# A change to a kernel

A Trainium2 kernel in raw Bass. Each change is traced through the code before it is run; then its result is given, and at the end why.

## The inputs

From the reference program:

~~~python
kernel_name = 'mk_lm_tower_d2_tok_ids768_r4_9f496f'
~~~

The reference program's inputs, by name, type and shape:

~~~text
x: int32 [4, 512]
L0_tok_tok_embed: float32 [50257, 768]
L0_tok_W1: float32 [192, 768]
L0_tok_b1: float32 [192]
L0_tok_W2: float32 [192, 192]
L0_tok_b2: float32 [192]
L0_attn_Wqkv: float32 [192, 576]
L0_attn_bqkv: float32 [576]
L0_attn_Wproj: float32 [192, 192]
L0_attn_bproj: float32 [192]
L0_attn_mean: float32 [192, 192]
L0_attn_logvar: float32 [192, 192]
L0_attn_mix_coef: float32 [192]
L0_ffn_ln1_w: float32 [192]
L0_ffn_ln1_b: float32 [192]
L0_ffn_ln2_w: float32 [192]
L0_ffn_ln2_b: float32 [192]
L0_ffn_attn_qkv_w: float32 [192, 576]
L0_ffn_attn_qkv_b: float32 [576]
L0_ffn_attn_proj_w: float32 [192, 192]
L0_ffn_attn_proj_b: float32 [192]
L0_ffn_w_g: float32 [192, 8]
L0_ffn_exp_fc_w: float32 [8, 192, 768]
L0_ffn_exp_fc_b: float32 [8, 1, 768]
L0_ffn_exp_proj_w: float32 [8, 768, 192]
L0_ffn_exp_proj_b: float32 [8, 1, 192]
L1_attn_Wq: float32 [192, 192]
L1_attn_bq: float32 [192]
L1_attn_Wk: float32 [192, 192]
L1_attn_bk: float32 [192]
L1_attn_Wv: float32 [192, 192]
L1_attn_bv: float32 [192]
L1_attn_Wo: float32 [192, 192]
L1_attn_bo: float32 [192]
L1_attn_lambda_q1: float32 [8]
L1_attn_lambda_k1: float32 [8]
L1_attn_lambda_q2: float32 [8]
L1_attn_lambda_k2: float32 [8]
L1_attn_subln_w: float32 [16]
L1_ffn_norm_scale: float32 [192]
L1_ffn_gate_w: float32 [16, 192]
L1_ffn_gate_b: float32 [16]
L1_ffn_mlp1_w: float32 [16, 768, 192]
L1_ffn_mlp1_b: float32 [16, 768]
L1_ffn_mlp2_w: float32 [16, 192, 384]
L1_ffn_mlp2_b: float32 [16, 192]
~~~

## The kernel

This version passes the check below. Parts that the changes do not touch are left out, as marked.

~~~python
from contextlib import ExitStack
import numpy as np
import concourse.bass as bass
from concourse import mybir
F32 = mybir.dt.float32
BF16 = mybir.dt.bfloat16
U32 = mybir.dt.uint32
I32 = mybir.dt.int32
ALU = mybir.AluOpType
ACT = mybir.ActivationFunctionType
AX = mybir.AxisListType
P = 128
B, S = 4, 512
N = B * S
# ... lines 15 to 18 left out
NH = 12
# ... lines 20 to 44 left out
def build_constants(nc, cx, sb, sem):
# ... lines 46 to 48 left out
    k["before"] = sb("before", [P, P], F32)
# ... lines 50 to 55 left out
    with nc.Block() as block:
        @block.gpsimd
        def _(pool):
# ... lines 59 to 63 left out
            def select(name, pattern, base, mult, op, fill):
# ... lines 65 to 67 left out
                return nc.gpsimd.affine_select(out=t, in_=t, pattern=pattern, compare_op=op, fill=fill, base=base,
                                               channel_multiplier=mult)
# ... lines 70 to 78 left out
def embed(nc, k, sem, d, h):
    FK = FRONT // P
    RING = 2
    with ExitStack() as cx:
        def sb(name, shape, dt=F32):
            return cx.enter_context(nc.sbuf_tensor(name, shape, dt))
        def ps(name, shape, dt=F32):
            return cx.enter_context(nc.psum_tensor(name, shape, dt))
# ... lines 87 to 102 left out
        with nc.Block() as block:
# ... lines 104 to 158 left out
            def _(act_):
                act_.wait_ge(weights_in, 64)
                for b in range(B):
                    for m in range(2):
# ... lines 163 to 165 left out
                        nc.scalar.activation(act[:, b % RING, m, :], hid[0:HC, m, :], ACT.Gelu, bias=b1[:, m:m + 1])\
# ... lines 167 to 186 left out
def normalise(nc, k, sem, tag, src, dst, dstT=None, gain=None, shift=None, rms=False, ahead=()):
    QT = NT // 4
    with ExitStack() as cx:
        def sb(name, shape, dt=F32):
            return cx.enter_context(nc.sbuf_tensor(tag + name, shape, dt))
# ... lines 192 to 198 left out
        slot = [cx.enter_context(nc.psum_tensor(f"{tag}slot{i}", [P, 512], F32)) for i in range(2)]
# ... lines 200 to 204 left out
        with nc.Block() as block:
# ... lines 206 to 212 left out
            def _(dve):
# ... lines 214 to 220 left out
                if rms:
                    link(dve, chain, n, nc.vector.tensor_tensor(root[:], mv[:, :, 0], mv[:, :, 0], ALU.mult))
# ... lines 223 to 230 left out
                for q in range(0, NT, QT):
                    for t in range(q, q + QT):
                        if rms:
                            last = nc.vector.tensor_scalar(dst[:, t, :], src[:, t, :], rstd[:, t:t + 1], None, ALU.mult)
                        else:
                            last = nc.vector.tensor_scalar(dst[:, t, :], src[:, t, :], mv[:, t, 0:1], rstd[:, t:t + 1],
                                                           ALU.subtract, ALU.mult)
                    part = dst[:, q:q + QT, :]
                    if gain is not None:
                        link(dve, chain, n, last)
                        last = nc.vector.tensor_tensor(part, part, gain_bc[:].unsqueeze(1).to_broadcast([P, QT, C]), ALU.mult)
                    if shift is not None:
                        link(dve, chain, n, last)
                        last = nc.vector.tensor_tensor(part, part, shift_bc[:].unsqueeze(1).to_broadcast([P, QT, C]), ALU.add)
# ... lines 245 to 256 left out
            def _(act):
# ... lines 258 to 263 left out
                for t in range(NT if dstT is not None else 0):
                    act.wait_ge(transposed, t + 1)
                    nc.scalar.activation(dstT[0:HC, :, t * P:(t + 1) * P],
                                         slot[t % 2][0:HC, 0:2 * P].rearrange("p (c t) -> p c t", c=2), ACT.Copy)\
                        .then_inc(moved, 1)
def project_qkv(nc, k, sem, tag, d, xT, q_pieces, k_pieces, vals, keys=None, guard=False):
    with ExitStack() as cx:
        def sb(name, shape, dt=F32):
            return cx.enter_context(nc.sbuf_tensor(tag + name, shape, dt))
# ... lines 273 to 280 left out
        slot = [cx.enter_context(nc.psum_tensor(f"{tag}slot{i}", [P, 512], F32)) for i in range(4)]
# ... lines 282 to 289 left out
        if keys is None:
            items += [("k", c, b) for c in range(2) for b in range(B)]
        splits = list(items)
        if keys is not None:
            items += [("key", i, 0) for i in range(6)]
        items += [("v", t, 0) for t in range(NT)]
        with nc.Block() as block:
            @block.sync
            def _(sp):
                loads = [(wq[:], d["Wq"]), (wk[:], d["Wk"]), (wv[:], d["Wv"]), (bq[:], d["bq"]), (bk[:], d["bk"]),
                         (bv[:], d["bv"].partition_broadcast(P))]
                if keys is not None:
# ... lines 302 to 319 left out
            def _(pe):
                pe.wait_ge(weights_in, 16 * (7 if keys is not None else 6))
# ... lines 322 to 344 left out
            def _(dve):
                cnt = [0]
                def lowest(n):
                    dve.wait_ge(mid_ready, n + 1)
                    nc.vector.tensor_tensor(piece[2][:, n % R, :], rest[:, n % R, :], piece[1][:, n % R, :], ALU.subtract)\
                        .then_inc(lo_ready, 1)
                dve.wait_ge(weights_in, 16 * (7 if keys is not None else 6))
                for n, (what, c, b) in enumerate(items):
                    if n == len(splits):
                        lowest(n - 1)
# ... lines 355 to 357 left out
                    if what == "v":
# ... lines 359 to 364 left out
                        continue
                    if what == "key":
                        nc.vector.tensor_scalar(keys[:, c // 2, (c % 2) * S:(c % 2 + 1) * S], src[:],
                                                bkp[:, c // 4:c // 4 + 1], None, ALU.add).then_inc(ring.free[n % 4], 1)
                        continue
# ... lines 370 to 374 left out
                    if n >= R:
                        dve.wait_ge(pieces_out[r], 48 * (n // R))
                    nc.vector.tensor_copy(piece[0][:, r, :], x[:, r, :]).then_inc(hi_ready, 1)
                    dve.wait_ge(hi_ready, n + 1)
                    nc.vector.tensor_tensor(rest[:, r, :], x[:, r, :], piece[0][:, r, :], ALU.subtract)\
                        .then_inc(rest_ready, 1)
                    if n >= 1:
                        lowest(n - 1)
            @block.scalar
            def _(act):
                def whole(n):
                    what, c, b = items[n]
                    ring.wait_ready(act, n)
                    if n >= R:
                        act.wait_ge(rest_ready, n - R + 1)
                    nc.scalar.activation(x[:, n % R, :], slot[n % 4][0:HC, :], ACT.Identity,
                                         bias=(bq if what == "q" else bk)[:, c:c + 1]).then_inc(ring.free[n % 4], 1)
                act.wait_ge(weights_in, 16 * (7 if keys is not None else 6))
                whole(0)
                for n in range(len(splits)):
                    r = n % R
                    if n + 1 < len(splits):
                        whole(n + 1)
                    act.wait_ge(rest_ready, n + 1)
                    if n >= R:
                        act.wait_ge(pieces_out[r], 48 * (n // R))
                    nc.scalar.activation(piece[1][:, r, :], rest[:, r, :], ACT.Copy).then_inc(mid_ready, 1)
def mixture_tables(nc, sem, d, tab):
    with ExitStack() as cx:
        def sb(name, shape, dt=F32):
            return cx.enter_context(nc.sbuf_tensor("mt_" + name, shape, dt))
        mean = sb("mean", [P, 2, C])
        logvar = sb("logvar", [P, 2, C])
        mix = sb("mix", [P, C])
        emix = sb("emix", [P, C])
        top, neg_top, esum, log_esum, off, half_log2 = (sb(x, [P, 1]) for x in (
            "top", "neg_top", "esum", "log_esum", "off", "half_log2"))
        loads, chain = sem("mt_loads"), sem("mt_chain")
        top_ready, exp_ready, log_ready, scale_ready = (sem("mt_" + x) for x in (
            "top_ready", "exp_ready", "log_ready", "scale_ready"))
        with nc.Block() as block:
            @block.sync
            def _(sp):
                for t, name in ((mean, "mix_mean"), (logvar, "mix_logvar")):
                    sp.dma_start(t[:, 0, :], d[name][0:P, :]).then_inc(loads, 16)
                    sp.dma_start(t[0:64, 1, :], d[name][P:C, :]).then_inc(loads, 16)
                    sp.dma_start(t[64:P, 1, :], d[name][P:C, :]).then_inc(loads, 16)
                sp.dma_start(mix[:], d["mix_coef"].partition_broadcast(P)).then_inc(loads, 16)
            @block.scalar
            def _(act):
                act.wait_ge(top_ready, 1)
                nc.scalar.activation(emix[:], mix[:], ACT.Exp, bias=neg_top[:], accum_out=esum[:]).then_inc(exp_ready, 1)
                nc.scalar.activation(tab[:, 0], logvar[:], ACT.Exp, scale=-0.5, bias=half_log2[:]).then_inc(scale_ready, 1)
                act.wait_ge(exp_ready, 1)
                nc.scalar.activation(log_esum[:], esum[:], ACT.Ln).then_inc(log_ready, 1)
            @block.vector
            def _(dve):
                cnt = [0]
                dve.wait_ge(loads, 16 * 7)
                nc.vector.memset(half_log2[:], float(-0.5 * np.log(2.0)))
                link(dve, chain, cnt, nc.vector.tensor_reduce(top[:], mix[:], axis=AX.X, op=ALU.max))
                nc.vector.tensor_scalar(neg_top[:], top[:], -1.0, None, ALU.mult).then_inc(top_ready, 1)
                dve.wait_ge(log_ready, 1)
                link(dve, chain, cnt, nc.vector.tensor_tensor(off[:], neg_top[:], log_esum[:], ALU.subtract))
                link(dve, chain, cnt, nc.vector.tensor_scalar(emix[:], mix[:], off[:], float(-0.5 * np.log(2.0 * np.pi)),
                                                              ALU.add, ALU.add))
                dve.wait_ge(scale_ready, 1)
                nc.vector.scalar_tensor_tensor(out=tab[:, 2], in0=logvar[:], scalar=-0.5,
                                               in1=emix[:].unsqueeze(1).to_broadcast([P, 2, C]), op0=ALU.mult, op1=ALU.add)
                nc.vector.scalar_tensor_tensor(out=tab[:, 1], in0=mean[:], scalar=-1.0, in1=tab[:, 0],
# ... lines 445 to 456 stand in the diff
    with ExitStack() as cx:
        def sb(name, shape, dt=F32):
            return cx.enter_context(nc.sbuf_tensor("mk_" + name, shape, dt))
        buf = sb("buf", [P, 2, G, W])
        neg_max = sb("neg_max", [P, 2, W])
# ... lines 462 to 467 stand in the diff
            "squared", "lowered", "off_dve", "off_pool", "exped", "summed"))
        dropped, alpha_ready, scaled_ready, total_ready = (sem("mk_" + x) for x in (
# ... lines 470 to 475 stand in the diff
            if isinstance(g, int) and g < by:
                ch, g = ch - 1, g + NG
            return None if ch < 0 or (ch == BLOCKS and isinstance(g, int)) or ch > BLOCKS else (ch, g - by)
        def each_group(engine, step):
            for ch in range(BLOCKS + 1):
                for g in range(2):
                    step(ch, g, g, ch * NG + g)
                if ch < BLOCKS:
                    with engine.Fori(1, NG // 2) as i:
                        for par in range(2):
                            step(ch, 2 * i + par, par, 2 * i + (ch * NG + par))
        def finish(engine, ops, ch):
            count = [4 * ch]
            engine.wait_ge(log_ready, ch + 1)
            link(engine, chain, count, ops.tensor_tensor(mixed[:], mixed[:], last_neg_max[:], ALU.subtract))
            if ch:
                engine.wait_ge(stored, 48 * ch)
            link(engine, chain, count, ops.tensor_copy(piece[0][:], mixed[:]))
            link(engine, chain, count, ops.tensor_tensor(mixed[:], mixed[:], piece[0][:], ALU.subtract))
            link(engine, chain, count, ops.tensor_copy(piece[1][:], mixed[:]))
            ops.tensor_tensor(piece[2][:], mixed[:], piece[1][:], ALU.subtract).then_inc(pieces_ready, 1)
# ... lines 497 to 574 stand in the diff
                finish(dve, nc.vector, BLOCKS - 1)
            @block.gpsimd
# ... lines 577 to 583 stand in the diff
                        nc.gpsimd.memset(drop[:], -HUGE).then_inc(dropped, 1)
                    else:
                        nc.gpsimd.tensor_tensor(drop[:], neg_max[:, par, :], neg_max[:, 1 - par, :], ALU.subtract)\
                            .then_inc(dropped, 1)
                    for j in range(D, G, PART):
                        part = buf[:, par, j:j + PART, :]
                        nc.gpsimd.tensor_tensor(part, part, neg_max[:, par, :].unsqueeze(1).to_broadcast([P, PART, W]),
                                                ALU.subtract).then_inc(off_pool, 1)
                for ch in range(BLOCKS):
                    group(ch, 0, 0)
                    group(ch, 1, 1)
                    if ch:
                        finish(pool, nc.gpsimd, ch - 1)
                    with pool.Fori(1, NG // 2) as i:
                        for par in range(2):
                            group(ch, 2 * i + par, par)
                    if ch:
                        pool.wait_ge(pieces_ready, ch)
                    nc.gpsimd.tensor_copy(last_neg_max[:], neg_max[:, 1, :]).then_inc(kept_ready, 1)
            @block.tensor
            def _(pe):
                def sums(ch, g, par, first=False, logged=False):
                    n = ch * NG + g
                    for j in range(G):
                        if j < D and j % PART == 0:
                            pe.wait_ge(exped, n * EXPS + j // PART + 1)
                        elif j >= D:
                            pe.wait_ge(exped, n * EXPS + D // PART + j - D + 1)
                        if j == 0 and not first:
                            pe.wait_ge(scaled_ready, n)
                            if logged:
                                pe.wait_ge(log_ready, ch)
                        for w in range(0, W, 512):
                            mm = nc.tensor.matmul(total[par][:, w:w + 512], k["ident"][:], buf[:, par, j, w:w + 512],
                                                  start=j == 0, stop=False)
                        if j % PART == PART - 1:
                            mm.then_inc(summed, 1)
                    pe.wait_ge(scaled_ready, n + 1)
                    for w in range(0, W, 512):
                        mm = nc.tensor.matmul(total[par][:, w:w + 512], k["ident"][:], scaled[:, w:w + 512],
                                              start=False, stop=True)
                    mm.then_inc(total_ready, 1)
                for ch in range(BLOCKS):
                    sums(ch, 0, 0, first=ch == 0)
                    sums(ch, 1, 1, logged=ch > 0)
                    with pe.Fori(1, NG // 2) as i:
                        sums(ch, 2 * i, 0)
                        sums(ch, 2 * i + 1, 1)
            @block.sync
            def _(sp):
                for ch in range(BLOCKS):
                    sp.wait_ge(pieces_ready, ch + 1)
                    for i in range(3):
                        if ch < 2:
                            sp.dma_start(k_pieces[i, 0:P, ch * W:(ch + 1) * W], piece[i][:]).then_inc(stored, 16)
                        else:
                            sp.dma_start(k_pieces[i, P:C, 0:W], piece[i][0:64, :]).then_inc(stored, 16)
                            sp.dma_start(k_pieces[i, P:C, W:N], piece[i][64:P, :]).then_inc(stored, 16)
                sp.wait_ge(stored, 48 * 4)
PAIRS = [(0, 0), (0, 1), (1, 0), (1, 1), (0, 2), (2, 0), (1, 2), (2, 1), (2, 2)]
ROWS = 96
def attend(nc, k, sem, tag, q_pieces, k_pieces, vals, yT, heads, scale, causal=False, sum_factor=1.0, neg_lambda=None):
    hd = C // heads
    subs = heads // NH
    GH = 4 * subs
    pairs = PAIRS[:6] if hd == HD else PAIRS
    U = NC4 * subs
    ES = 2 * subs * TPB
    LEAD = 2
    LOADS = 16 * 2 * len(pairs)
    GROUPS = [(s, kt) for s in range(subs) for kt in range(TPB)]
    HALF = len(GROUPS) // 2
    def step(c, maxima=True, before_last=True, last=True, norm=False, rows=True):
        todo = []
        def part(mx, groups, norm=False, rows=None):
            nonlocal todo
            todo += mx[:LEAD]
            mx = mx[LEAD:]
            if rows:
                todo.append(rows)
            for i, (back, xc, g) in enumerate(groups):
                todo += [("exp", (back, xc, *GROUPS[g], half, 2 * g + half)) for half in range(2)]
                share = -(-len(mx) // (len(groups) - i))
                todo += mx[:share // 2]
                if g > 0:
                    weigh(back, xc, g - 1)
                elif (back, xc) != (0, 0) or norm:
                    weigh(*((back, xc - 1) if xc else (back - 1, NC4 - 1)), len(GROUPS) - 1)
                if norm and i == 0:
                    todo.append(("gather", ()))
                if norm and i == 1:
                    todo += [("spread", (u,)) for u in range(U)]
                todo += mx[share // 2:share]
                mx = mx[share:]
            todo += mx
        def weigh(back, xc, g):
            nonlocal todo
            todo.append(("weigh", (back, xc, *GROUPS[g], g)))
            if GROUPS[g][1] == TPB - 1:
                todo.append(("copy", (back, xc, GROUPS[g][0])))
        mx = [("max", (c, l, qt)) for l in range(GH) for qt in range(TPB)] if maxima else []
        two, one = [(-1, 1), (-1, 2), (0, 0)][c], [(-1, 2), (0, 0), (0, 1)][c]
        part(mx[:len(mx) // 2], [(*two, g) for g in range(HALF, 2 * HALF)] if before_last else [],
             rows=("rows", (0, c - 1) if c else (-1, NC4 - 1)) if rows else None)
        part(mx[len(mx) // 2:], [(*one, g) for g in range(HALF)] if last else [], norm)
        if maxima:
            todo.append(("pieces", (c,)))
        if not last:
            if before_last:
                weigh(*two, len(GROUPS) - 1)
                todo += [("gather", ())] + [("spread", (u,)) for u in range(U)]
        return todo
# ... lines 696 to 701 left out
    first, n_first = numbered(step(0, before_last=False, last=False, rows=False) + step(1, before_last=False) + step(2))
    middle, n_middle = numbered(step(0) + step(1, norm=True) + step(2))
    after, _ = numbered(step(0, maxima=False) + step(1, maxima=False, last=False, rows=False))
    def base(b):
        return 0 if isinstance(b, int) and b == 0 else b * n_middle - (n_middle - n_first)
    def number_of(events, what, *args):
        return next(n for w, a_, n in events if w == what and a_ == args)
    def ge(eng, s, value):
        if not isinstance(value, int) or value > 0:
# ... lines 711 to 716 left out
    def exp_base(b, back, c):
        return 3 * b * ES + (3 * back + c) * ES
# ... lines 719 to 722 left out
    with ExitStack() as cx:
        def sb(name, shape, dt=F32):
            return cx.enter_context(nc.sbuf_tensor(tag + name, shape, dt))
# ... lines 726 to 738 left out
        exp_slot = [cx.enter_context(nc.psum_tensor(f"{tag}exp_slot{i}", [P, 2, S], F32)) for i in range(2)]
        dve_slot = [cx.enter_context(nc.psum_tensor(f"{tag}dve_slot{i}", [P, S], F32)) for i in range(2)]
        ctx = [cx.enter_context(nc.psum_tensor(f"{tag}ctx{i}", [P, S], F32)) for i in range(2)]
# ... lines 742 to 747 left out
        with nc.Block() as block:
            @block.sync
            def _(sp):
                def load(b, c):
                    if not isinstance(b, int) or b > 0:
# ... lines 753 to 785 left out
            def _(pool):
# ... lines 787 to 795 left out
                back = spread_sel[:].rearrange("p u (j e) -> p u j e", j=4)
                nc.gpsimd.affine_select(out=back, in_=back, pattern=[[-4, U], [-1, 4], [0, VP]], compare_op=ALU.not_equal,
# ... lines 798 to 809 left out
            def _(pe):
                def run(b, events):
                    for what, args, n in events:
# ... lines 813 to 844 left out
                        elif what == "exp":
                            back, c, s, kt, half, e = args
                            if e == 0:
                                pe.wait_ge(rows_in, 16 * (3 * b + (3 * back + c + 1)))
                            ge(pe, probs_ready, exp_base(b, back, c) + (e - 1))
# ... lines 850 to 858 left out
                        elif what == "weigh":
                            back, c, s, kt, i = args
                            u = c * subs + s
                            if kt == 0:
                                ge(pe, ctx_copied, b * U + (back * U + (u - 1 if u else 0)))
                            if (s, kt) == (0, 0):
                                pe.wait_ge(vb_ready, 3 * b + (3 * back + c + 1))
                            lo = q_from(kt)
                            for half in range(2):
                                e = 2 * i + half
                                pe.wait_ge(probs_ready, exp_base(b, back, c) + (e + 1))
# ... lines 870 to 877 left out
            def _(act):
                def run(b, events):
                    for what, args, n in events:
                        if what == "exp":
                            back, c, s, kt, half, e = args
                            lo = q_from(kt)
                            act.wait_ge(for_exp, exp_base(b, back, c) + (e + 1))
                            ge(act, probs_used, exp_base(b, back, c) + (e - 3))
                            nc.scalar.activation(pt[:, e % 4, :, lo:S], exp_slot[e % 2][:, :, lo:S], ACT.Exp, scale=scale)\
# ... lines 887 to 889 left out
            def _(dve):
                def run(b, events):
                    links = 0
                    def linked(ins, step):
# ... lines 894 to 896 left out
                        dve.wait_ge(chain, (3 * b + step) * 4 + links % 4 if links % 4 else (3 * b + step + 1) * 4)
                    for what, args, n in events:
# ... lines 899 to 904 left out
                        elif what == "pieces":
                            dve.wait_ge(emptied, base(b) + n)
                            c, = args
                            linked(nc.vector.tensor_scalar(top[:], top[:], -1.0, None, ALU.mult), c)
                            linked(nc.vector.tensor_copy(top_pieces[:, :, 0, :], top[:]), c)
                            linked(nc.vector.tensor_tensor(rest[:], top[:], top_pieces[:, :, 0, :], ALU.subtract), c)
                            linked(nc.vector.tensor_copy(top_pieces[:, :, 1, :], rest[:]), c)
                            nc.vector.tensor_tensor(top_pieces[:, :, 2, :], rest[:], top_pieces[:, :, 1, :], ALU.subtract)\
# ... lines 913 to 917 left out
                        elif what == "copy":
                            back, c, s = args
                            u = c * subs + s
                            dve.wait_ge(probs_used, exp_base(b, back, c) + (s + 1) * (ES // subs))
                            if events is middle and (back, c, s) == (0, 0, 0):
# ... lines 923 to 929 left out
                        elif what == "spread":
# ... lines 931 to 933 left out
                            if subs == 1:
                                nc.vector.tensor_tensor(out, ctx_sb[:, u, :], dve_slot[n % 2][:], ALU.mult).then_inc(emptied, 1)
                                continue
                            nc.vector.tensor_tensor(ctx_sb[:, u, :], ctx_sb[:, u, :], dve_slot[n % 2][:], ALU.mult)\
                                .then_inc(emptied, 1)
                            if s == 1:
                                dve.wait_ge(emptied, base(b) + (n + 1))
                                nc.vector.scalar_tensor_tensor(out=out, in0=ctx_sb[:, u, :], scalar=neg_lambda[:],
                                                               in1=ctx_sb[:, u - 1, :], op0=ALU.mult, op1=ALU.add)\
# ... lines 943 to 946 left out
def attention_lambda(nc, sem, d, neg_lambda, init):
    W = C // NH // 2
    with ExitStack() as cx:
        vecs = cx.enter_context(nc.sbuf_tensor("la_vecs", [P, 4, W], F32))
        prod = cx.enter_context(nc.sbuf_tensor("la_prod", [P, 2, W], F32))
        dots = cx.enter_context(nc.sbuf_tensor("la_dots", [P, 2], F32))
        exps = cx.enter_context(nc.sbuf_tensor("la_exps", [P, 2], F32))
        diff = cx.enter_context(nc.sbuf_tensor("la_diff", [P, 1], F32))
        vecs_in, chain, dots_ready, exps_ready = sem("la_vecs_in"), sem("la_chain"), sem("la_dots_ready"), sem("la_exps_ready")
        with nc.Block() as block:
# ... lines 957 to 961 left out
            def _(act):
                act.wait_ge(dots_ready, 1)
                nc.scalar.activation(exps[:], dots[:], ACT.Exp).then_inc(exps_ready, 1)
            @block.vector
            def _(dve):
                n = [0]
                dve.wait_ge(vecs_in, 64)
                link(dve, chain, n, nc.vector.tensor_tensor(prod[:], vecs[:, 0:2, :], vecs[:, 2:4, :], ALU.mult))
                nc.vector.tensor_reduce(dots[:], prod[:], axis=AX.X, op=ALU.add).then_inc(dots_ready, 1)
                dve.wait_ge(exps_ready, 1)
                link(dve, chain, n, nc.vector.tensor_tensor(diff[:], exps[:, 1:2], exps[:, 0:1], ALU.subtract))
                nc.vector.tensor_scalar(neg_lambda[:], diff[:], -init, None, ALU.add)
def head_rms(nc, k, sem, d, yT, factor):
    items = [(c, b) for c in range(NC4) for b in range(B)]
    R = 4 * len(items)
    with ExitStack() as cx:
        def sb(name, shape, dt=F32):
            return cx.enter_context(nc.sbuf_tensor("hr_" + name, shape, dt))
# ... lines 980 to 986 left out
        means = cx.enter_context(nc.psum_tensor("hr_means", [R, S], F32))
        slot = [cx.enter_context(nc.psum_tensor(f"hr_slot{i}", [P, S], F32)) for i in range(2)]
# ... lines 989 to 992 left out
        with nc.Block() as block:
# ... lines 994 to 999 left out
            def _(pool):
# ... lines 1001 to 1006 left out
                back = spread_sel[:].rearrange("p n (j e) -> p n j e", j=4)
                nc.gpsimd.affine_select(out=back, in_=back, pattern=[[-4, len(items)], [-1, 4], [0, VP]],
# ... lines 1009 to 1011 left out
            def _(dve):
                nc.vector.memset(eps[:], EPS)
                nc.vector.memset(weight[:], 0.0).then_inc(cleared, 1)
                for n, (c, b) in enumerate(items):
                    part = yT[:, c, b * S:(b + 1) * S]
                    if n >= 2:
                        dve.wait_ge(gathered, n - 1)
                    nc.vector.tensor_tensor(square[:, n % 2, :], part, part, ALU.mult).then_inc(square_ready, 1)
                dve.wait_ge(weight_in, 64)
                nc.vector.tensor_scalar(weight[:], weight[:], factor, None, ALU.mult).then_inc(weight_ready, 1)
# ... lines 1022 to 1024 left out
                for n, (c, b) in enumerate(items):
                    part = yT[:, c, b * S:(b + 1) * S]
                    dve.wait_ge(spread, n + 1)
                    nc.vector.scalar_tensor_tensor(out=part, in0=part, scalar=weight[:], in1=slot[n % 2][:],
                                                   op0=ALU.mult, op1=ALU.mult).then_inc(done, 1)
# ... lines 1030 to 1043 left out
            def _(act):
                act.wait_ge(cleared, 1)
                act.wait_ge(gathered, len(items))
                nc.scalar.activation(root[:], means[:], ACT.Sqrt, bias=eps[0:R, :]).then_inc(root_ready, 1)
def project_out(nc, k, sem, tag, d, yT, resid, out):
    with ExitStack() as cx:
        def sb(name, shape, dt=F32):
            return cx.enter_context(nc.sbuf_tensor(tag + name, shape, dt))
# ... lines 1052 to 1054 left out
        slot = [cx.enter_context(nc.psum_tensor(f"{tag}slot{i}", [P, 512], F32)) for i in range(2)]
# ... lines 1056 to 1087 left out
def route(nc, k, sem, tag, d, x, xT, E, K, capacity, tiles, slot_put, slot_get, weight, comb, tile_expert, rows_in, zero_tiles):
    G = K if capacity else 1
    NE = NT * E
    with ExitStack() as cx:
        def sb(name, shape, dt=F32):
            return cx.enter_context(nc.sbuf_tensor(tag + name, shape, dt))
# ... lines 1094 to 1105 left out
        counted = sb("counted", [P, G, NT, E])
        tot = sb("tot", [P, G, NT, E])
        run = [sb(f"run{i}", [P, G, NT, E]) for i in range(2)]
        rank = sb("rank", [P, G, NT, E])
# ... lines 1110 to 1125 left out
        acc_logit = cx.enter_context(nc.psum_tensor(tag + "acc_logit", [P, 512], F32))
        acc_before = cx.enter_context(nc.psum_tensor(tag + "acc_before", [P, 512], F32))
        acc_total = cx.enter_context(nc.psum_tensor(tag + "acc_total", [P, 512], F32))
# ... lines 1129 to 1131 left out
        with nc.Block() as block:
            @block.sync
            def _(sp):
# ... lines 1135 to 1138 left out
                for i in range(tiles // zero_tiles):
                    part = rows_in[i * zero_tiles * P:(i + 1) * zero_tiles * P, :]
                    sp.dma_start(part.rearrange("(a p) c -> p a c", p=P), zeros[:]).then_inc(filled, 16)
# ... lines 1142 to 1151 left out
            def _(pe):
# ... lines 1153 to 1160 left out
                nc.tensor.matmul(acc_before[:, 0:G * NE], k["before"][:], cols, start=True, stop=True)
                nc.tensor.matmul(acc_total[:, 0:G * NE], k["ones"][:], cols, start=True, stop=True).then_inc(counts_ready, 1)
            @block.scalar
            def _(act):
                act.wait_ge(gap_ready, 1)
                nc.scalar.activation(expo[:], gap[:], ACT.Exp).then_inc(expo_ready, 1)
            @block.vector
            def _(dve):
# ... lines 1169 to 1182 left out
                for j in range(K):
                    do(V.tensor_reduce(best[:, j, :], logit[:], axis=AX.X, op=ALU.max))
                    do(V.tensor_tensor(same[:], logit[:], over_e(best[:, j, :]), ALU.is_equal))
                    do(V.scalar_tensor_tensor(out=key[:], in0=same[:], scalar=-64.0,
                                              in1=io_e[:].unsqueeze(1).to_broadcast(whole), op0=ALU.mult, op1=ALU.add))
                    do(V.tensor_reduce(least[:], key[:], axis=AX.X, op=ALU.min))
                    do(V.tensor_tensor(hot[:, j], key[:], over_e(least[:]), ALU.is_equal))
                    if j < K - 1:
                        do(V.scalar_tensor_tensor(out=logit[:], in0=hot[:, j], scalar=-3e38, in1=logit[:],
                                                  op0=ALU.mult, op1=ALU.add))
# ... lines 1193 to 1198 left out
                for j in range(K):
                    last = V.tensor_tensor(gap[:, j], best[:, j], best[:, 0], ALU.subtract)
# ... lines 1201 to 1204 left out
                do(V.tensor_tensor(weight[:], expo[:], inv[:].unsqueeze(1).to_broadcast([P, K, NT]), ALU.mult))
                dve.wait_ge(counts_ready, 1)
                grid = "p (g t e) -> p g t e"
                do(V.tensor_copy(tot[:], acc_total[:, 0:G * NE].rearrange(grid, g=G, t=NT)))
# ... lines 1209 to 1214 left out
                do(V.tensor_tensor(rank[:], a[:], tot[:], ALU.subtract))
                do(V.tensor_tensor(rank[:], rank[:], acc_before[:, 0:G * NE].rearrange(grid, g=G, t=NT), ALU.add))
                if capacity:
                    do(V.tensor_tensor(rank[:, 1], rank[:, 1], a[:, 0, NT - 1, :].unsqueeze(1).to_broadcast(whole), ALU.add))
                    do(V.tensor_scalar(start[:], io_e[:], float(capacity), None, ALU.mult))
                    do(V.tensor_scalar(end[0][:], start[:], float(capacity), None, ALU.add))
                    last_end = end[0]
                else:
# ... lines 1223 to 1225 left out
                    do(V.tensor_scalar(padded[:], padded[:], float(P), None, ALU.mult))
# ... lines 1227 to 1233 left out
                    do(V.tensor_tensor(start[:], last_end[:], padded[:], ALU.subtract))
# ... lines 1235 to 1239 left out
                for j in range(K):
                    g = j if capacity else 0
                    do(V.tensor_tensor(prod[:, j], hot[:, j], rank[:, g], ALU.mult))
                    do(V.tensor_tensor(prod2[:, j], hot[:, j], start[:].unsqueeze(1).to_broadcast(whole), ALU.mult))
# ... lines 1244 to 1246 left out
                if capacity:
                    do(V.tensor_scalar(valid[:], rank_k[:], float(capacity), None, ALU.is_lt))
                    do(V.tensor_tensor(weight[:], weight[:], valid[:], ALU.mult))
                    do(V.tensor_scalar(put_f[:], valid[:], float(-tiles * P), float(tiles * P), ALU.mult, ALU.add))
                    do(V.tensor_tensor(put_f[:], put_f[:], slot_k[:], ALU.add))
                    do(V.tensor_tensor(slot_k[:], slot_k[:], valid[:], ALU.mult))
# ... lines 1253 to 1256 left out
                do(V.tensor_tensor(comb[:], hot[:, 0], over_e(weight[:, 0]), ALU.mult))
                for j in range(1, K):
                    do(V.tensor_tensor(prod[:, j], hot[:, j], over_e(weight[:, j]), ALU.mult))
                    do(V.tensor_tensor(comb[:], comb[:], prod[:, j], ALU.add))
def dispatch(nc, sem, tag, x, K, slot_put, rows_in, total):
    sent = sem(tag + "sent")
    with nc.Block() as block:
        @block.gpsimd
        def _(pool):
            for t in range(NT):
                for j in range(K):
                    pool.indirect_dma_start(out=rows_in, out_offset=bass.IndirectOffsetOnAxis(ap=slot_put[:, j, t:t + 1], axis=0),
                                            in_=x[:, t, :], in_offset=None, bounds_check=total - 1, oob_is_err=False)\
                        .then_inc(sent, 16)
            pool.wait_ge(sent, 16 * NT * K)
def experts(nc, k, sem, tag, d, E, F, A, swiglu, tiles, tile_expert, rows_in, rows_out, w1, w2, weights_in, load_w2):
# ... lines 1273 to 1275 left out
    with ExitStack() as cx:
        def sb(name, shape, dt=F32):
            return cx.enter_context(nc.sbuf_tensor(tag + name, shape, dt))
        def ps(name, shape, dt=F32):
            return cx.enter_context(nc.psum_tensor(tag + name, shape, dt))
# ... lines 1281 to 1300 left out
        def ge(eng, s, value):
            if not isinstance(value, int) or value > 0:
# ... lines 1303 to 1309 left out
        with nc.Block() as block:
# ... lines 1311 to 1400 left out
            def _(dve):
# ... lines 1402 to 1411 left out
                def activate(i, par):
# ... lines 1413 to 1421 left out
                    nc.vector.scalar_tensor_tensor(out=lin[:, par, :], in0=lin[:, par, :], scalar=1.0, in1=glu[:, par, :],
                                                   op0=ALU.add, op1=ALU.mult).then_inc(mix_ready, 1)
# ... lines 1424 to 1426 left out
                    nc.vector.tensor_tensor(act_sb[:, par, :], lin[:, par, :], gate[:, par, :], ALU.mult).then_inc(act_ready, 1)
# ... lines 1428 to 1440 left out
            def _(act):
                def activate(i, par):
                    if swiglu:
                        act.wait_ge(glu_ready, i + 1)
                        ge(act, act_ready, i - 1)
                        nc.scalar.activation(gate[:, par, :], glu[:, par, :], ACT.Sigmoid, scale=ALPHA).then_inc(gate_ready, 1)
# ... lines 1447 to 1451 left out
                def move_y(i, par, half):
                    act.wait_ge(y_ready, i + 1)
                    if not isinstance(half, int) or half > 0:
                        act.wait_ge(sent[par], 16 * half)
                    nc.scalar.activation(y[:, par, :], y_ps[:, 0:C], ACT.Copy).then_inc(y_moved, 1)
# ... lines 1457 to 1470 left out
def combine(nc, k, sem, tag, d, E, K, slot_get, weight, comb, rows_out, first, second, out):
    R = 8
    with ExitStack() as cx:
        def sb(name, shape, dt=F32):
            return cx.enter_context(nc.sbuf_tensor(tag + name, shape, dt))
# ... lines 1476 to 1486 left out
        with nc.Block() as block:
# ... lines 1488 to 1513 left out
            def _(act):
                for t in range(NT):
                    act.wait_ge(turned, t + 1)
                    nc.scalar.activation(combT[:, t, :], turned_ps[0:E, t % 2, 0:P], ACT.Copy).then_inc(moved, 1)
            @block.vector
            def _(dve):
                n_links = [0]
                link(dve, chain, n_links, nc.vector.tensor_tensor(base[:], first[:], second[:], ALU.add))
                for t in range(NT):
# ... lines 1523 to 1526 left out
                    for j in range(K):
# ... lines 1528 to 1530 left out
                        nc.vector.scalar_tensor_tensor(out=dst, in0=got[:, n % R, :], scalar=weight[:, j, t:t + 1], in1=prev,
                                                       op0=ALU.mult, op1=ALU.add).then_inc(used, 1)
                        dve.wait_ge(used, n + 1)
                        prev = dst
def mixture_of_experts(nc, k, sem, tag, d, scope, prepare, E, K, F, A, swiglu, capacity, tiles, first, second, out):
    total = tiles * P
    rows_in = nc.dram_tensor(tag + "rows_in", (total, C), F32, kind="Internal").ap()
    rows_out = nc.dram_tensor(tag + "rows_out", (total, C), F32, kind="Internal").ap()
    with scope() as tables:
# ... lines 1540 to 1547 left out
        with scope() as tokens:
# ... lines 1549 to 1557 left out
            dispatch(nc, sem, tag + "d_", x, K, slot_put, rows_in, total)
# ... lines 1559 to 1570 left out
def tower(nc, d, out):
    with ExitStack() as cx:
        def sb(name, shape, dt=F32):
            return cx.enter_context(nc.sbuf_tensor(name, shape, dt))
        held = []
        def sem(name):
            held.append(nc.alloc_semaphore(name=name))
            return held[-1]
# ... lines 1579 to 1590 left out
        def mixture_keyed_attention():
            with scope() as attn:
                vals = attn.sb("vals0", [P, NT, VW])
                with scope() as mix:
                    keys = mix.sb("keys", [P, 3, N // 2])
                    tab = mix.sb("tab", [P, 3, 2, C])
                    with scope() as norm:
                        x, xT = norm.sb("x0", [P, NT, C]), norm.sb("xT0", [HC, 2, N])
                        normalise(nc, k, sem, "n0_", h, x, xT)
                        project_qkv(nc, k, sem, "p0_", d["mix"], xT, q_pieces, k_pieces, vals, keys=keys)
                    mixture_tables(nc, sem, d, tab)
                    mixture_keys(nc, k, sem, tab, keys, k_pieces)
# ... lines 1603 to 1639 left out
        def gated_experts():
            with scope() as moe:
                x = moe.sb("x4", [P, NT, C])
                normalise(nc, k, sem, "n5_", h, x)
                mixture_of_experts(nc, k, sem, "m1_", d["moe1"], scope,
                                   lambda t, tT, ahead: normalise(nc, k, sem, "n6_", x, t, tT, d["moe1"]["scale"],
# ... lines 1646 to 1657 left out
def kernel(**inputs):
# ... lines 1659 to 1671 left out
    bias = a["L0_attn_bqkv"].reshape(C, 3)
# ... lines 1673 to 1733 left out
~~~

## The check

Each version is built for the chip and then run in the instruction-level simulator with its race detector on. The run must end, and the outputs must be finite and agree with the reference within bounds. A version can fail by a data race, a semaphore race, a deadlock, NaN or inf, wrong values, a read of memory that it has not written, or a refusal by the build. The simulator fills memory that was never written with NaN and refuses most reads of bytes that still belong to an earlier tile.

## Change 1, to the kernel above

~~~diff
--- before.py
+++ after.py
@@ -445,12 +445,11 @@
                                                op0=ALU.mult, op1=ALU.mult)
 def mixture_keys(nc, k, sem, tab, keys, k_pieces):
     G = 12
-    D = 8
+    D = 6
     PART = 2
     EXPS = D // PART + G - D
     POOLS = (G - D) // PART
     PARTS = G // PART
-    LATE = PARTS - 2
     NG = C // G
     BLOCKS = 3
     W = N // 2
@@ -462,6 +461,7 @@
         last_neg_max = sb("last_neg_max", [P, W])
         drop, alpha, scaled, mixed = (sb(x, [P, W]) for x in ("drop", "alpha", "scaled", "mixed"))
         piece = [sb(f"piece{i}", [P, W], BF16) for i in range(3)]
+        key_ps = cx.enter_context(nc.psum_tensor("mk_key_ps", [P, W], F32))
         total = [cx.enter_context(nc.psum_tensor(f"mk_total{i}", [P, W], F32)) for i in range(2)]
         lowest = cx.enter_context(nc.psum_tensor("mk_lowest", [P, W], F32))
         squared, lowered, off_dve, off_pool, exped, summed = (sem("mk_" + x) for x in (
@@ -470,6 +470,7 @@
             "dropped", "alpha_ready", "scaled_ready", "total_ready"))
         log_ready, kept_ready, pieces_ready = (sem("mk_" + x) for x in ("log_ready", "kept_ready", "pieces_ready"))
         chain, stored = sem("mk_chain"), sem("mk_stored")
+        copied, keys_ready = sem("mk_copied"), sem("mk_keys_ready")
         def column(t, ch, m):
             return tab[:, t, ch // 2, bass.ds(m, 1)]
         def back(ch, g, by):
@@ -497,78 +498,74 @@
         with nc.Block() as block:
             @block.scalar
             def _(act):
-                def squares(ch, g, par, n, part):
-                    if not isinstance(n, int) or n >= 2:
-                        act.wait_ge(summed, (n - 2) * PARTS + part + 1)
-                    for j in range(part * PART, part * PART + PART):
-                        nc.scalar.activation(buf[:, par, j, :], keys[:, ch, :], ACT.Square, scale=column(0, ch, g * G + j),
+                def squares(ch, g, par, n):
+                    if isinstance(g, int) and g == 0:
+                        if ch:
+                            act.wait_ge(squared, n * G)
+                        nc.scalar.activation(key_ps[:], keys[:, ch, :], ACT.Copy).then_inc(keys_ready, 1)
+                        act.wait_ge(keys_ready, ch + 1)
+                    for j in range(G):
+                        if j % PART == 0 and (not isinstance(n, int) or n >= 2):
+                            act.wait_ge(summed, (n - 2) * PARTS + j // PART + 1)
+                        nc.scalar.activation(buf[:, par, j, :], key_ps[:], ACT.Square, scale=column(0, ch, g * G + j),
                                              bias=column(1, ch, g * G + j)).then_inc(squared, 1)
-                def exps(ch, g, par, n, part):
-                    if part * PART < D:
-                        act.wait_ge(off_dve, n * D + part * PART + PART)
-                        both = buf[:, par, part * PART:part * PART + PART, :]
-                        nc.scalar.activation(both, both, ACT.Exp, scale=-1.0).then_inc(exped, 1)
-                        return
-                    act.wait_ge(off_pool, n * POOLS + part - D // PART + 1)
-                    for j in range(part * PART, part * PART + PART):
-                        nc.scalar.activation(buf[:, par, j, :], buf[:, par, j, :], ACT.Exp, scale=-1.0,
-                                             bias=column(2, ch, g * G + j)).then_inc(exped, 1)
+                def exps(ch, g, par, n):
+                    for part in range(PARTS):
+                        if part * PART < D:
+                            act.wait_ge(off_dve, n * D + part * PART + PART)
+                            both = buf[:, par, part * PART:part * PART + PART, :]
+                            nc.scalar.activation(both, both, ACT.Exp, scale=-1.0).then_inc(exped, 1)
+                            continue
+                        act.wait_ge(off_pool, n * POOLS + part - D // PART + 1)
+                        for j in range(part * PART, part * PART + PART):
+                            nc.scalar.activation(buf[:, par, j, :], buf[:, par, j, :], ACT.Exp, scale=-1.0,
+                                                 bias=column(2, ch, g * G + j)).then_inc(exped, 1)
                 def step(ch, g, par, n):
-                    for part in range(PARTS):
-                        if ch < BLOCKS:
-                            squares(ch, g, par, n, part)
-                        if part == 0 and back(ch, g, 2):
-                            exps(*back(ch, g, 2), par, n - 2, PARTS - 1)
-                        if part > 0 and back(ch, g, 1):
-                            exps(*back(ch, g, 1), 1 - par, n - 1, part - 1)
-                        if part == 1 and back(ch, g, 1):
-                            act.wait_ge(dropped, n)
-                            if not isinstance(n, int) or n >= 2:
-                                act.wait_ge(scaled_ready, n - 1)
-                            nc.scalar.activation(alpha[:], drop[:], ACT.Exp).then_inc(alpha_ready, 1)
-                        if part == LATE and isinstance(g, int) and g == 1 and ch > 0:
-                            act.wait_ge(total_ready, ch * NG + 1)
-                            if ch > 1:
-                                act.wait_ge(pieces_ready, ch - 1)
-                            nc.scalar.activation(mixed[:], total[1][:], ACT.Ln).then_inc(log_ready, 1)
+                    if ch < BLOCKS:
+                        squares(ch, g, par, n)
+                    if back(ch, g, 1):
+                        act.wait_ge(dropped, n)
+                        if not isinstance(n, int) or n >= 2:
+                            act.wait_ge(scaled_ready, n - 1)
+                        nc.scalar.activation(alpha[:], drop[:], ACT.Exp).then_inc(alpha_ready, 1)
+                        exps(*back(ch, g, 1), 1 - par, n - 1)
+                    if isinstance(g, int) and g == 1 and ch > 0:
+                        act.wait_ge(total_ready, ch * NG + 1)
+                        if ch > 1:
+                            act.wait_ge(pieces_ready, ch - 1)
+                        nc.scalar.activation(mixed[:], total[1][:], ACT.Ln).then_inc(log_ready, 1)
                 each_group(act, step)
             @block.vector
             def _(dve):
-                def minimum(ch, g, par, n, j):
-                    dve.wait_ge(squared, n * G + j + 1)
-                    if not isinstance(n, int) or n > 0 or j > 0:
-                        dve.wait_ge(lowered, n * G + j)
-                    if j == G - 1 and (not isinstance(n, int) or n >= 2):
+                def step(ch, g, par, n):
+                    if ch == BLOCKS:
+                        return
+                    for j in range(G):
+                        dve.wait_ge(squared, n * G + j + 1)
+                        if not isinstance(n, int) or n > 0 or j > 0:
+                            dve.wait_ge(lowered, n * G + j)
+                        if j == 0 and (not isinstance(n, int) or n > 0):
+                            dve.wait_ge(copied, n)
+                            dve.wait_ge(off_dve, n * D)
+                        if j == 0 and isinstance(g, int) and g == 0:
+                            nc.vector.tensor_scalar(lowest[:], buf[:, par, j, :], column(2, ch, g * G + j), None, ALU.subtract)\
+                                .then_inc(lowered, 1)
+                        else:
+                            nc.vector.scalar_tensor_tensor(out=lowest[:], in0=buf[:, par, j, :], scalar=column(2, ch, g * G + j),
+                                                           in1=lowest[:], op0=ALU.subtract, op1=ALU.min).then_inc(lowered, 1)
+                    dve.wait_ge(lowered, (n + 1) * G)
+                    if not isinstance(n, int) or n >= 2:
                         dve.wait_ge(dropped, n)
-                        dve.wait_ge(off_dve, (n - 1) * D)
-                        if isinstance(g, int) and g == 1 and ch > 0:
+                        if isinstance(g, int) and g == 1:
                             dve.wait_ge(kept_ready, ch)
-                    out = lowest[:] if j < G - 1 else neg_max[:, par, :]
-                    if j == 0 and isinstance(g, int) and g == 0:
-                        nc.vector.tensor_scalar(out, buf[:, par, j, :], column(2, ch, g * G + j), None, ALU.subtract)\
-                            .then_inc(lowered, 1)
-                    else:
-                        nc.vector.scalar_tensor_tensor(out=out, in0=buf[:, par, j, :], scalar=column(2, ch, g * G + j),
-                                                       in1=lowest[:] if j else neg_max[:, 1 - par, :],
-                                                       op0=ALU.subtract, op1=ALU.min).then_inc(lowered, 1)
-                def take_off(ch, g, par, j):
-                    nc.vector.scalar_tensor_tensor(out=buf[:, par, j, :], in0=buf[:, par, j, :],
-                                                   scalar=column(2, ch, g * G + j), in1=neg_max[:, par, :],
-                                                   op0=ALU.subtract, op1=ALU.subtract).then_inc(off_dve, 1)
-                def step(ch, g, par, n):
-                    if back(ch, g, 1):
-                        dve.wait_ge(lowered, n * G)
-                    for j in range(G):
-                        if j < D and back(ch, g, 1):
-                            take_off(*back(ch, g, 1), 1 - par, j)
-                        if ch < BLOCKS:
-                            minimum(ch, g, par, n, j)
-                        if j == LATE * PART and back(ch, g, 1):
-                            dve.wait_ge(alpha_ready, n)
-                            dve.wait_ge(total_ready, n)
-                            if isinstance(g, int) and g == 1 and ch > 0:
-                                dve.wait_ge(log_ready, ch)
-                            nc.vector.tensor_tensor(scaled[:], total[par][:], alpha[:], ALU.mult).then_inc(scaled_ready, 1)
+                    nc.vector.tensor_copy(neg_max[:, par, :], lowest[:]).then_inc(copied, 1)
+                    for j in range(D):
+                        nc.vector.scalar_tensor_tensor(out=buf[:, par, j, :], in0=buf[:, par, j, :],
+                                                       scalar=column(2, ch, g * G + j), in1=lowest[:],
+                                                       op0=ALU.subtract, op1=ALU.subtract).then_inc(off_dve, 1)
+                    dve.wait_ge(alpha_ready, n + 1)
+                    dve.wait_ge(total_ready, n + 1)
+                    nc.vector.tensor_tensor(scaled[:], total[1 - par][:], alpha[:], ALU.mult).then_inc(scaled_ready, 1)
                 nc.vector.memset(total[1][:], 0.0).then_inc(total_ready, 1)
                 each_group(dve, step)
                 dve.wait_ge(kept_ready, BLOCKS)
@@ -577,7 +574,7 @@
             def _(pool):
                 def group(ch, g, par):
                     n = ch * NG + g
-                    pool.wait_ge(lowered, (n + 1) * G)
+                    pool.wait_ge(copied, n + 1)
                     if not isinstance(n, int) or n > 0:
                         pool.wait_ge(alpha_ready, n)
                     if isinstance(g, int) and g == 0:
~~~

### Trace

1. The diff, hunk by hunk.
   - Constants: `D` goes from 8 to 6 and `LATE` goes. With C = 192: G = 12, EXPS = 3 + 6 = 9, POOLS = 3, PARTS = 6, NG = 16, W = 1024.
   - PSUM: `key_ps` [P, 1024] F32 is added.
   - Semaphores: `copied` and `keys_ready` are added.
   - ScalarE: keys are copied into `key_ps`; squares, alpha, exps and `Ln` run as whole blocks.
   - VectorE: the running minimum stays in `lowest` and is copied to `neg_max`; the subtractions read `lowest`; `scaled` moves into its own group's step; its `log_ready` wait is gone.
   - GpSimd: `group` waits on `copied`.

2. Space. A [P, 1024] F32 tensor takes 4096 bytes, two banks. `key_ps` 2, `total` 2 x 2, `lowest` 2 make 8 banks, the whole of PSUM. Does an outer scope hold a bank? `attend` prints `exp_slot` 4, `dve_slot` 2 and `ctx` 2, also 8, so it too needs everything. The space fits. SBUF does not grow.

3. Operands. The ScalarE copy writes F32 to PSUM and Square reads it, both legal. `scalar_tensor_tensor` takes `buf` from SBUF and `lowest` from PSUM, one PSUM tensor input. GpSimd still reads only SBUF.

4. `key_ps` reuse. For ch = 1, g = 0, n = 16, ScalarE waits `squared` at 192, all squares of block 0, before the copy. It then waits `keys_ready` at 2 before Square reads. The write comes before the first read, and old readers are finished. Only ScalarE touches these banks.

5. `buf` reuse. Squares of n = 2, j = 0 wait `summed` at 1; j = 10 waits at 6. For n = 47, j = 10, the value is 45 * 6 + 6 = 276, the last pair of group 45. Those matmuls follow `exped`, which follows `off_dve` or `off_pool`, which follow all minima. For exps, part 2 waits `off_dve` n*6 + 6, and parts 3 to 5 wait `off_pool` n*3 + 1 to 3. PE waits n*9 + 1 to 3 for j = 0, 2, 4 and n*9 + 4 to 9 for j = 6 to 11. Counts agree with increments.

6. `lowest`. At n > 0, j = 0, VectorE waits `lowered` n*12, `copied` n and `off_dve` n*6, so the previous copy and six subtractions have completed before the overwrite. g = 0 starts afresh with `tensor_scalar`; other groups carry the minimum. This gives the same running value as the old chaining through `neg_max[1 - par]`.

7. `neg_max`. VectorE writes slot par at n after `dropped` n, so the drop of group n-1 has read it. What of the GpSimd subtractions of n-2? `squared` (n+1)*12 implies the squares of n, hence `summed` for n-2, hence `off_pool` for n-2. For g = 1, ch > 0 it waits `kept_ready` ch, protecting the copy into `last_neg_max`. With n = 1 nothing older reads slot 1: group 0 uses memset for `drop`. Closed.

8. Alpha, scaled, total. ScalarE in step n writes alpha for group n-1 after `dropped` n and `scaled_ready` n-1. VectorE step n waits `alpha_ready` n+1 and `total_ready` n+1. At n = 0 those are 1 and 1: ScalarE step 1 and the memset. Then `total[1]` (zero) times exp(-HUGE) is 0. At n = 1, `total_ready` 2 is PE group 0. The index `1 - par` picks group n-1. The last matmul of group n-1 has read `scaled` before it is overwritten, because `total_ready` n+1 follows it. PE group n+1 waits `scaled_ready` n+1 before it overwrites that total.

9. Could this form a cycle? ScalarE step 1 needs `dropped` 1, so `copied` 1 and squares 0. VectorE step 0 then obtains alpha 1. ScalarE step 2 needs `summed` 1 to 6 of group 0, which need exps of step 1 and no later scale; then `dropped` 2 needs `copied` 2, from VectorE step 1 after `scaled_ready` 1. In general VectorE step n waits on ScalarE step n+1, whose squares need sums of n-1, which start after `scaled_ready` n-1. Each dependency leads to an earlier item. At the tail, ScalarE step 48 supplies alpha 48 and exps of 47; step 49 takes `Ln` on `total_ready` 49, and VectorE's `finish` gets `log_ready` 3. No cycle.

10. The removed `dve.wait_ge(log_ready, ch)`. At n = 16 VectorE reads `total[1]` for `scaled` after `alpha_ready` 17 and `total_ready` 17. ScalarE step 17 reads `total[1]` for `Ln` after `total_ready` 17. Does a semaphore order the two reads? `Ln` does not wait on `scaled_ready` 17, and none of its other waits implies it. The Trainium skill's PSUM page says that two engines on one bank and quadrant at once collide, reads against reads included, so an overlap would be a fault.

11. Does it overlap? In step 17 the line order is alpha, then `exps` of group 16, then `Ln`. `exps` has three 2048-element and six 1024-element activations, roughly 10 us at the ScalarE page's per-element rate. VectorE's subtractions of group 16 need only the squares of step 16, so they can finish during step 17's squares. `total_ready` 17 needs PE group 15, whose sums the squares of step 17 already waited for. `scaled` therefore starts soon after alpha and lasts about 1.2 us, well before `Ln`. The separation is by length of work, not by a semaphore. The two accesses are reads, so neither value changes by order. The same holds at n = 32; at n = 48 VectorE has no step.

12. `Ln` against PE: `sums(ch, 1, 1)` still waits `log_ready` ch before writing `total[1]`. `mixed` remains guarded by `pieces_ready` ch-1.

13. Weighing. No wrong count, cycle, unwritten read or oversubscription was found. The riskiest access is the pair of `total[1]` reads at n = 16 and 32, kept apart by the `exps(*back(ch, g, 1), 1 - par, n - 1)` line standing between alpha and `Ln`. If a strict ordering of reads on a bank is demanded, this would be a data race; otherwise a pass is expected.

Verdict before the run: it passes the check (chance of passing: 62 in 100).

### Result

The version failed with a data race.

~~~text
PsumBankConflict: PSUM bank conflict (core 0): Activation READ(mk_total1) and the earlier DVE READ(mk_total1) both use PSUM bank 4, partitions 0-31, and nothing orders them: the earlier instruction is DVE instruction #476 and engine Activation is only synchronized with DVE instructions through #475.
Prior Instruction I-3245 : DVE TensorTensor wait:S[mk_total_ready]>=17 out=[dt.float32@mk_scaled_set:[[1024, 128], [1, 1024]]] in=[dt.float32@mk_total1_set:[[1024, 128], [1, 1024]], dt.float32@mk_alpha_set:[[1024, 128], [1, 1024]]] op=AluOpType.mult  update:S[mk_scaled_ready]++1
Current Instruction I-1665 : ACT Activation wait:S[mk_total_ready]>=17 out=[dt.float32@mk_mixed_set:[[1024, 128], [1, 1024]]] in=[dt.float32@mk_total1_set:[[1024, 128], [1, 1024]], 0, 1, 0] func=ActivationFunctionType.Ln  update:S[mk_log_ready]++1
~~~

## Trying a fix

Step 10 of the trace found it: `Ln` (I-1665) and the `scaled` multiply (I-3245) both wait only for `mk_total_ready` 17, then read `mk_total1`, bank 4. Repair: a `scaled_ready` wait before `Ln`, at 17 and 33; at ch = 3 no multiply exists and the count ends at 48.

~~~diff
--- before.py
+++ after.py
@@ -532,4 +532,6 @@
                     if isinstance(g, int) and g == 1 and ch > 0:
                         act.wait_ge(total_ready, ch * NG + 1)
+                        if ch < BLOCKS:
+                            act.wait_ge(scaled_ready, ch * NG + 1)
                         if ch > 1:
                             act.wait_ge(pieces_ready, ch - 1)
~~~

The multiply of VectorE step 16 raises `scaled_ready` to 17, step 32's to 33, so `Ln` starts after each read completes. No cycle appears: that multiply needs alpha 17, issued before `Ln`, and PE group 15, and nothing it waits for needs `log_ready` 1. The final `Ln` keeps its old waits, ordered through PE group 47. The remaining risk is a hidden fault in the longer run after this point; the other recounted orders of `lowest`, `neg_max` and `key_ps` hold. Chance of passing: 88 in 100.

The patched version passed the check.

The pass bears out the patch, which was not run on a chip. It cures the fault: `Ln` now waits for VectorE's read. A `log_ready` wait ahead of the multiply at g = 0, ch > 0 is another place, untested. The cause's "both wait only for" is false of the multiply, which also waits `alpha_ready` 17; that wait does not cover `Ln`.

## Why change 1 failed

The deciding rule is in the Trainium skill's PSUM page and in the message: two engines on one bank and quadrant must be kept apart, reads against reads included. Before the change `dve.wait_ge(log_ready, ch)` stood ahead of `scaled`, so VectorE read after `Ln`.

On a chip, overlapping reads would raise `PSUM_COLLISION` and could return wrong data. Whether they overlap there is not run; the long `exps` block between alpha and `Ln` makes it unlikely but does not guarantee it.

The trace in hindsight. Step 10 found the pair, the removed wait and the rule. Step 11 went wrong by closing it with "The separation is by length of work, not by a semaphore", and by adding "neither value changes by order". Durations do not order two accesses for the check, and the PSUM page says colliding reads mostly return wrong data. Step 13 then made the verdict depend on whether read ordering is demanded, which step 10 had already answered.

Step 11's sizes are right: three 2048-element and six 1024-element activations, about 10 us at the per-element rate alone and about 12 us with each activation's fixed cost. Its "need only the squares of step 16" leaves out `dropped` 16, for which the copy before the subtractions waits. The `neg_max` waits of step 7 hold. Step 2's `attend` total is 8 banks as printed. The patched version passed, so the check met no second fault.

To carry over. When a change removes a cross-engine wait beside a PSUM access, look for another semaphore that orders the two engines on that bank and quadrant, read against read included. A long stretch of work between them does not replace it.
